# A change to a kernel

A Trainium2 kernel in Tile. Each change is traced through the code before it is run; then its result is given, and at the end why.

## The inputs

From the reference program:

~~~python
kernel_name = 'mk_xattn_ffn_d4_seqx_r8_94c0ba'
~~~

The reference program's inputs, by name, type and shape:

~~~text
x: float32 [32, 64, 128]
ctx_1024: float32 [32, 64, 128]
L0_xattn_ln1_g: float32 [128]
L0_xattn_ln1_b: float32 [128]
L0_xattn_ln2_g: float32 [128]
L0_xattn_ln2_b: float32 [128]
L0_xattn_Wq: float32 [128, 1024]
L0_xattn_Wkv: float32 [128, 2048]
L0_xattn_Wo: float32 [1024, 128]
L0_ffn_ln_gamma: float32 [128]
L0_ffn_ln_beta: float32 [128]
L0_ffn_fc1_q: int32 [128, 512]
L0_ffn_fc1_scales: float32 [1, 512]
L0_ffn_fc1_bias: float32 [512]
L0_ffn_fc2_q: int32 [512, 128]
L0_ffn_fc2_scales: float32 [4, 128]
L0_ffn_fc2_bias: float32 [128]
L1_xattn_Wq: float32 [128, 128]
L1_xattn_bq: float32 [128]
L1_xattn_Wk: float32 [128, 128]
L1_xattn_bk: float32 [128]
L1_xattn_Wv: float32 [128, 128]
L1_xattn_bv: float32 [128]
L1_xattn_Wo: float32 [128, 128]
L1_xattn_bo: float32 [128]
L1_ffn_w_r1: float32 [128, 32]
L1_ffn_b_r1: float32 [32]
L1_ffn_w_r2: float32 [32, 8]
L1_ffn_b_r2: float32 [8]
L1_ffn_w_h1: float32 [128, 32]
L1_ffn_b_h1: float32 [32]
L1_ffn_w_h2: float32 [32, 1]
L1_ffn_b_h2: float32 [1]
L1_ffn_expert_w1: float32 [8, 256, 64]
L1_ffn_expert_b1: float32 [8, 64]
L1_ffn_expert_w2: float32 [8, 64, 384]
L1_ffn_expert_b2: float32 [8, 384]
L1_ffn_w_s1: float32 [256, 64]
L1_ffn_b_s1: float32 [64]
L1_ffn_w_s2: float32 [64, 384]
L1_ffn_b_s2: float32 [384]
L1_ffn_shared_weight: float32 []
L1_ffn_w_f1: float32 [128, 256]
L1_ffn_b_f1: float32 [256]
L1_ffn_w_f2: float32 [256, 128]
L1_ffn_b_f2: float32 [128]
L1_ffn_integration_weight: float32 [128]
L1_ffn_mu: float32 [128]
L2_xattn_Wq: float32 [128, 128]
L2_xattn_bq: float32 [128]
L2_xattn_Wk: float32 [128, 128]
L2_xattn_bk: float32 [128]
L2_xattn_Wv: float32 [128, 128]
L2_xattn_bv: float32 [128]
L2_xattn_Wo: float32 [128, 128]
L2_xattn_bo: float32 [128]
L2_ffn_W_in: float32 [128, 512]
L2_ffn_b_in: float32 [512]
L2_ffn_W_out: float32 [512, 128]
L2_ffn_b_out: float32 [128]
L3_xattn_Wq: float32 [128, 128]
L3_xattn_bq: float32 [128]
L3_xattn_Wk: float32 [128, 128]
L3_xattn_bk: float32 [128]
L3_xattn_Wv: float32 [128, 128]
L3_xattn_bv: float32 [128]
L3_xattn_Wo: float32 [128, 128]
L3_xattn_bo: float32 [128]
L3_ffn_gate_w: float32 [8, 128]
L3_ffn_weight: float32 [8, 128, 128]
~~~

## The kernel

This version passes the check below.

~~~python
import math
from contextlib import ExitStack
from types import SimpleNamespace
import numpy as np
import concourse.bass as bass
import concourse.tile as tile
from concourse import bass_isa, mybir
from concourse._compat import with_exitstack
from concourse.masks import make_identity
F32 = mybir.dt.float32
I32 = mybir.dt.int32
AF = mybir.ActivationFunctionType
ALU = mybir.AluOpType
AX = mybir.AxisListType
P = 128
NT = 16
NG = 4
GT = 4
GN = GT * P
UT = 2
UN = UT * P
S = 64
EPS = 1e-5
NEG = -1.0e30
ROUND = 12582912.0
DT = 0.1
NE = 9
COLS = [
    ("L0_xattn_ln1_g", 1), ("L0_xattn_ln1_b", 1), ("L0_xattn_ln2_g", 1), ("L0_xattn_ln2_b", 1),
    ("L0_ffn_ln_gamma", 1), ("L0_ffn_ln_beta", 1), ("L0_ffn_fc1_bias", 4), ("L0_ffn_fc2_bias", 1),
    ("L1_xattn_bq", 1), ("L1_xattn_bk", 1), ("L1_xattn_bv", 1), ("L1_xattn_bo", 1),
    ("L1_ffn_b_r1", 1), ("L1_ffn_b_r2", 1), ("L1_ffn_b_h1", 1), ("L1_ffn_w_h2", 1), ("L1_ffn_b_h2", 1),
    ("L1_ffn_expert_b1", 4), ("L1_ffn_b_s1", 1), ("L1_ffn_expert_b2", 24), ("L1_ffn_b_s2", 3),
    ("L1_ffn_shared_weight", 1), ("L1_ffn_b_f1", 2), ("L1_ffn_b_f2", 1),
    ("L1_ffn_integration_weight", 1), ("L1_ffn_mu", 1),
    ("L2_xattn_bq", 1), ("L2_xattn_bk", 1), ("L2_xattn_bv", 1), ("L2_xattn_bo", 1),
    ("L2_ffn_b_in", 4), ("L2_ffn_b_out", 1),
    ("L3_xattn_bq", 1), ("L3_xattn_bk", 1), ("L3_xattn_bv", 1), ("L3_xattn_bo", 1),
]
COL_AT = {}
for _name, _n in COLS:
    COL_AT[_name] = sum(n for _, n in COLS[: len(COL_AT)])
NCOL = sum(n for _, n in COLS)
SINGLE = ("L1_ffn_b_h2", "L1_ffn_shared_weight")
def col(K, name, i=0):
    at = COL_AT[name] + i
    return K.cols[:, at : at + 1]
def wide(K, shape, name):
    return K.ps.tile(shape, F32, tag="wide", name=name, bufs=3)
def narrow(K, shape, name):
    return K.ps.tile(shape, F32, tag="narrow", name=name, bufs=2)
def ln_stats(K, pool, xg):
    nc = K.nc
    n = xg.shape[1]
    st = pool.tile([P, n, 6], F32, name="ln_st")
    mv = pool.tile([P, n, 2], F32, name="ln_mv")
    for t in range(n):
        nc.vector.bn_stats(st[:, t, :], xg[:, t, :])
        nc.vector.bn_aggr(mv[:, t, :], st[:, t, :])
    rs = pool.tile([P, n], F32, name="ln_rs")
    nc.vector.tensor_scalar(rs, mv[:, :, 1], EPS, None, ALU.add)
    rstd = pool.tile([P, n], F32, name="ln_rstd")
    nc.gpsimd.tensor_tensor(rstd, rs, K.neghalf.to_broadcast([P, n]), ALU.pow)
    return mv, rstd
def ln_twice(K, pool, mv, rstd):
    nc = K.nc
    v2 = pool.tile([P, GT], F32, name="ln_v2")
    nc.vector.tensor_tensor(v2, mv[:, :, 1], rstd, ALU.mult)
    nc.vector.tensor_tensor(v2, v2, rstd, ALU.mult)
    nc.vector.tensor_scalar(v2, v2, EPS, None, ALU.add)
    r2 = pool.tile([P, GT], F32, name="ln_r2")
    nc.gpsimd.tensor_tensor(r2, v2, K.neghalf.to_broadcast([P, GT]), ALU.pow)
    nc.vector.tensor_tensor(r2, r2, rstd, ALU.mult)
    return r2
def ln_apply(K, out, xg, mv, rstd):
    for t in range(xg.shape[1]):
        K.nc.vector.tensor_scalar(
            out[:, t, :], xg[:, t, :], mv[:, t, 0:1], rstd[:, t : t + 1], ALU.subtract, ALU.mult
        )
def normed(K, pool, xg, name):
    mv, rstd = ln_stats(K, pool, xg)
    xn = pool.tile(list(xg.shape), F32, name=name)
    ln_apply(K, xn, xg, mv, rstd)
    return xn
def turned(K, src, name):
    ps = narrow(K, [P, src.shape[1] * P], name)
    for t in range(src.shape[1]):
        K.nc.tensor.transpose(ps[:, t * P : (t + 1) * P], src[:, t, :], K.ident)
    return ps
def softmax(K, pool, src, mask, n, k, sub_engine, name):
    nc = K.nc
    e = pool.tile([P, n, k], F32, name=f"{name}_e")
    if mask is not None:
        nc.vector.tensor_tensor(e, src, mask.unsqueeze(1).to_broadcast([P, n, k]), ALU.add)
        src = e
    nm = pool.tile([P, n], F32, name=f"{name}_nm")
    nc.vector.tensor_reduce(nm, src, AX.X, ALU.max, negate=True)
    sub_engine.tensor_tensor(e, src, nm.unsqueeze(2).to_broadcast([P, n, k]), ALU.add)
    nc.scalar.activation(e, e, AF.Exp)
    rs = pool.tile([P, n], F32, name=f"{name}_rs")
    nc.vector.tensor_reduce(rs, e, AX.X, ALU.add)
    nc.vector.reciprocal(rs, rs)
    return e, rs
def bias_row(K, pool, terms, name):
    nc = K.nc
    ps = narrow(K, [P, P], f"{name}_ps")
    for i, (vec, mat) in enumerate(terms):
        nc.tensor.matmul(
            ps, vec.to_broadcast([P, P]), mat, start=(i == 0), stop=(i == len(terms) - 1)
        )
    row = pool.tile([P, P], F32, name=name)
    nc.vector.tensor_copy(row, ps)
    return row
def top2(K, pool, lg, below, name):
    nc = K.nc
    n = lg.shape[1]
    full = [P, n, 8]
    hots, tops = [], []
    for i in range(2):
        m = pool.tile([P, n], F32, name=f"{name}_m{i}")
        nc.vector.tensor_reduce(m, lg, AX.X, ALU.max)
        s = pool.tile(full, F32, name=f"{name}_s{i}")
        nc.vector.tensor_tensor(s, lg, m.unsqueeze(2).to_broadcast(full), ALU.is_equal)
        nc.vector.tensor_tensor(s, s, K.rank.unsqueeze(1).to_broadcast(full), ALU.mult)
        ms = pool.tile([P, n], F32, name=f"{name}_ms{i}")
        nc.vector.tensor_reduce(ms, s, AX.X, ALU.max)
        hot = pool.tile(full, F32, name=f"{name}_hot{i}")
        nc.vector.tensor_tensor(hot, s, ms.unsqueeze(2).to_broadcast(full), ALU.is_equal)
        if i == 0:
            rest = pool.tile(full, F32, name=f"{name}_rest")
            nc.vector.scalar_tensor_tensor(rest, hot, below, lg, ALU.mult, ALU.add)
            lg = rest
        hots.append(hot)
        tops.append(m)
    return hots, tops
def constants(K, pool):
    nc = K.nc
    K.ident = pool.tile([P, P], F32, name="ident")
    make_identity(nc, K.ident)
    K.neghalf = pool.tile([P, 1], F32, name="neghalf")
    nc.vector.memset(K.neghalf, -0.5)
    K.pair_mask = pool.tile([P, P], F32, name="pair_mask")
    nc.vector.memset(K.pair_mask, NEG)
    for b in range(2):
        nc.vector.memset(K.pair_mask[b * S : (b + 1) * S, b * S : (b + 1) * S], 0.0)
    K.causal = pool.tile([P, S], F32, name="causal")
    K.outside = pool.tile([P, S], F32, name="outside")
    nc.gpsimd.memset(K.causal, 0.0)
    nc.gpsimd.memset(K.outside, 0.0)
    for b in range(2):
        half = slice(b * S, (b + 1) * S)
        nc.gpsimd.affine_select(
            out=K.causal[half, :], in_=K.causal[half, :], compare_op=ALU.is_ge, fill=NEG,
            base=0, pattern=[[-1, S]], channel_multiplier=1,
        )
        for sign in (1, -1):
            nc.gpsimd.affine_select(
                out=K.outside[half, :], in_=K.outside[half, :], compare_op=ALU.is_ge, fill=1.0,
                base=16, pattern=[[-sign, S]], channel_multiplier=sign,
            )
    K.head = pool.tile([P, 16], F32, name="head")
    nc.gpsimd.memset(K.head, 1.0)
    nc.gpsimd.affine_select(
        out=K.head, in_=K.head, compare_op=ALU.is_ge, fill=0.0,
        base=0, pattern=[[-8, 16]], channel_multiplier=1,
    )
    nc.gpsimd.affine_select(
        out=K.head, in_=K.head, compare_op=ALU.is_ge, fill=0.0,
        base=7, pattern=[[8, 16]], channel_multiplier=-1,
    )
    K.parity = pool.tile([P, P], F32, name="parity")
    nc.vector.memset(K.parity, 0.0)
    by_head = K.parity.rearrange("p (j r d) -> p j r d", r=2, d=8)
    for r in range(2):
        nc.vector.memset(by_head[r * S : (r + 1) * S, :, r, :], 1.0)
    K.rank = pool.tile([P, 8], F32, name="rank")
    for e in range(8):
        nc.vector.memset(K.rank[:, e : e + 1], float(8 - e))
def context(K):
    K.ctxT = []
    for g in range(NG):
        ps = turned(K, K.ctx[g], "ctx_ps")
        ct = K.const.tile([P, GN], F32, name=f"ctxT{g}")
        K.nc.scalar.copy(ct, ps)
        K.ctxT.append(ct)
def l0_xattn(K):
    with (
        K.tc.tile_pool(name="l0x_g", bufs=2, reuse_waits="tile") as gp,
        K.tc.tile_pool(name="l0x_t", bufs=2, reuse_waits="tile") as tp,
    ):
        for g in range(NG):
            nc = K.nc
            xg = K.x[g]
            kv = gp.tile([P, 2 * GT, 2 * S], F32, name="kv")
            cn = normed(K, gp, K.ctx[g], "cn")
            ps = turned(K, cn, "cn_ps")
            nc.vector.tensor_scalar(
                kv[:, :, 0:S], ps.rearrange("p (b s) -> p b s", s=S),
                col(K, "L0_xattn_ln1_g"), col(K, "L0_xattn_ln1_b"), ALU.mult, ALU.add,
            )
            mv, rstd = ln_stats(K, gp, xg)
            r12 = ln_twice(K, gp, mv, rstd)
            lat = gp.tile([P, GT, P], F32, name="lat")
            ln_apply(K, lat, xg, mv, r12)
            ps = turned(K, lat, "lat_ps")
            nc.vector.tensor_scalar(
                kv[:, :, S : 2 * S], ps.rearrange("p (b s) -> p b s", s=S),
                col(K, "L0_xattn_ln2_g"), col(K, "L0_xattn_ln2_b"), ALU.mult, ALU.add,
            )
            for t in range(GT):
                l0_xattn_tile(K, tp, kv[:, 2 * t : 2 * t + 2, :], xg[:, t, :])
def l0_xattn_tile(K, tp, kv, x):
    nc = K.nc
    qT = tp.tile([P, 8, P], F32, name="qT")
    ps = wide(K, [P, 8, P], "q_ps")
    for c in range(8):
        nc.tensor.matmul(
            ps[:, c, :].rearrange("p (b s) -> p b s", s=S),
            K.Wq[:, c * P : (c + 1) * P], kv[:, :, S : 2 * S], start=True, stop=True,
        )
    nc.scalar.activation(qT, ps, AF.Copy, scale=1.0 / math.sqrt(64.0))
    kT = tp.tile([P, 8, 2 * P], F32, name="kT")
    kvf = kv.rearrange("p b s -> p (b s)")
    for hf in range(2):
        ps = wide(K, [P, 4, 2 * P], "k_ps")
        for j in range(4):
            c = hf * 4 + j
            nc.tensor.matmul(
                ps[:, j, :], K.Wkv[:, c * P : (c + 1) * P], kvf, start=True, stop=True
            )
        nc.scalar.copy(kT[:, hf * 4 : hf * 4 + 4, :], ps)
    vs = []
    for b in range(2):
        ps = wide(K, [P, 1024], "v_ps")
        for n in range(2):
            nc.tensor.matmul(
                ps[:, n * 512 : (n + 1) * 512], kv[:, b, :],
                K.Wkv[:, 1024 + n * 512 : 1024 + (n + 1) * 512], start=True, stop=True,
            )
        v = tp.tile([P, 1024], F32, name=f"v{b}")
        nc.vector.tensor_copy(v, ps)
        vs.append(v)
    o = tp.tile([P, 16, S], F32, name="o")
    for hf in range(2):
        ps = wide(K, [P, 2, 4, P], "s_ps")
        for j in range(4):
            for r in range(2):
                rows = slice(r * S, (r + 1) * S)
                for b in range(2):
                    nc.tensor.matmul(
                        ps[b * S : (b + 1) * S, r, j, :],
                        qT[rows, hf * 4 + j, b * S : (b + 1) * S],
                        kT[rows, hf * 4 + j, b * P : (b + 1) * P],
                        start=True, stop=True,
                    )
        e, rs = softmax(K, tp, ps.rearrange("p r j k -> p (r j) k"), None, 8, P, nc.vector, "s0")
        ps = wide(K, [P, 8, P], "p_ps")
        for i in range(8):
            nc.tensor.transpose(ps[:, i, :], e[:, i, :], K.ident)
        pT = tp.tile([P, 8, P], F32, name="pT")
        nc.scalar.copy(pT, ps)
        po = narrow(K, [P, 4, 2, S], "o_ps")
        for j in range(4):
            for r in range(2):
                h = (hf * 4 + j) * 2 + r
                for b in range(2):
                    nc.tensor.matmul(
                        po[b * S : (b + 1) * S, j, r, :],
                        pT[:, r * 4 + j, b * S : (b + 1) * S],
                        vs[b][:, h * S : (h + 1) * S],
                        start=True, stop=True,
                    )
        nc.vector.tensor_tensor(
            o[:, hf * 8 : hf * 8 + 8, :].rearrange("p (j r) d -> p j r d", r=2), po,
            rs.rearrange("p (r j) -> p j r", r=2).unsqueeze(3).to_broadcast([P, 4, 2, S]), ALU.mult,
        )
    ps = wide(K, [P, 8, P], "oT_ps")
    for c in range(8):
        nc.tensor.transpose(ps[:, c, :], o[:, 2 * c : 2 * c + 2, :].rearrange("p h d -> p (h d)"), K.ident)
    oT = tp.tile([P, 8, P], F32, name="oT")
    nc.scalar.copy(oT, ps)
    ps = narrow(K, [P, P], "wo_ps")
    for c in range(8):
        nc.tensor.matmul(ps, oT[:, c, :], K.Wo[:, c, :], start=(c == 0), stop=(c == 7))
    nc.vector.tensor_tensor(x, ps, x, ALU.add)
def l0_ffn(K):
    nc = K.nc
    with (
        K.tc.tile_pool(name="l0f_w", bufs=1, reuse_waits="tile") as wp,
        K.tc.tile_pool(name="l0f", bufs=2, reuse_waits="tile") as gp,
    ):
        w1 = wp.tile([P, 512], F32, name="w1")
        nc.vector.tensor_scalar(w1, K.fc1_q, -128.0, None, ALU.add)
        nc.vector.tensor_tensor(w1, w1, K.fc1_s, ALU.mult)
        w2 = wp.tile([P, 4, P], F32, name="w2")
        nc.vector.tensor_scalar(w2, K.fc2_q, -128.0, 0.5, ALU.add, ALU.mult)
        nc.vector.tensor_tensor(w2, w2, K.fc2_s, ALU.mult)
        b2 = bias_row(K, wp, [(col(K, "L0_ffn_fc2_bias"), K.ident)], "b2")
        nc.vector.tensor_scalar(b2, b2, 0.5, None, ALU.mult)
        for g in range(NG):
            xg = K.x[g]
            mv, rstd = ln_stats(K, gp, xg)
            r12 = ln_twice(K, gp, mv, rstd)
            xn = gp.tile([P, GT, P], F32, name="xn")
            ln_apply(K, xn, xg, mv, rstd)
            h = gp.tile([P, GT, P], F32, name="h")
            ln_apply(K, h, xg, mv, r12)
            ps = turned(K, h, "h_ps")
            hT = gp.tile([P, GN], F32, name="hT")
            nc.vector.tensor_scalar(
                hT, ps, col(K, "L0_ffn_ln_gamma"), col(K, "L0_ffn_ln_beta"), ALU.mult, ALU.add
            )
            yT = gp.tile([P, 4, GN], F32, name="yT")
            for c in range(4):
                ps = wide(K, [P, GN], "y_ps")
                nc.tensor.matmul(ps, w1[:, c * P : (c + 1) * P], hT, start=True, stop=True)
                nc.scalar.activation(yT[:, c, :], ps, AF.Silu, bias=col(K, "L0_ffn_fc1_bias", c))
            nc.gpsimd.tensor_tensor(xn, xn, b2.unsqueeze(1).to_broadcast([P, GT, P]), ALU.add)
            nc.gpsimd.tensor_tensor(xg, xg, xn, ALU.add)
            ps = narrow(K, [P, GT, P], "z_ps")
            for t in range(GT):
                for c in range(4):
                    nc.tensor.matmul(
                        ps[:, t, :], yT[:, c, t * P : (t + 1) * P], w2[:, c, :],
                        start=(c == 0), stop=(c == 3),
                    )
            nc.vector.tensor_tensor(xg, ps, xg, ALU.add)
def l1_xattn(K):
    nc = K.nc
    w = K.w["L1_xattn"]
    with (
        K.tc.tile_pool(name="l1x_w", bufs=1, reuse_waits="tile") as wp,
        K.tc.tile_pool(name="l1x", bufs=2, reuse_waits="tile") as gp,
    ):
        bo = bias_row(K, wp, [(col(K, "L1_xattn_bv"), w["Wo"]), (col(K, "L1_xattn_bo"), K.ident)], "l1_bo")
        for g in range(NG):
            xg = K.x[g]
            qn = normed(K, gp, xg, "qn")
            ps = turned(K, qn, "qn_ps")
            qnT = gp.tile([P, GN], F32, name="qnT")
            nc.scalar.copy(qnT, ps)
            ps = wide(K, [P, GN], "q1_ps")
            nc.tensor.matmul(ps, w["Wq"], qnT, start=True, stop=True)
            qT = gp.tile([P, GN], F32, name="q1T")
            nc.vector.tensor_scalar(
                qT, ps, col(K, "L1_xattn_bq"), 1.0 / math.sqrt(128.0), ALU.add, ALU.mult
            )
            ps = wide(K, [P, GN], "k1_ps")
            nc.tensor.matmul(ps, w["Wk"], K.ctxT[g], start=True, stop=True)
            kT = gp.tile([P, GN], F32, name="k1T")
            nc.scalar.activation(kT, ps, AF.Identity, bias=col(K, "L1_xattn_bk"))
            ps = wide(K, [P, GT, P], "v1_ps")
            for t in range(GT):
                nc.tensor.matmul(
                    ps[:, t, :], K.ctxT[g][:, t * P : (t + 1) * P], w["Wv"], start=True, stop=True
                )
            v = gp.tile([P, GT, P], F32, name="v1")
            nc.scalar.copy(v, ps)
            ps = narrow(K, [P, GT, P], "s1_ps")
            for t in range(GT):
                cols = slice(t * P, (t + 1) * P)
                nc.tensor.matmul(ps[:, t, :], qT[:, cols], kT[:, cols], start=True, stop=True)
            e, rs = softmax(K, gp, ps, K.pair_mask, GT, P, nc.vector, "s1")
            ps = turned(K, e, "p1_ps")
            pT = gp.tile([P, GN], F32, name="p1T")
            nc.scalar.copy(pT, ps)
            ps = narrow(K, [P, GT, P], "o1_ps")
            for t in range(GT):
                nc.tensor.matmul(ps[:, t, :], pT[:, t * P : (t + 1) * P], v[:, t, :], start=True, stop=True)
            o = gp.tile([P, GT, P], F32, name="o1")
            for t in range(GT):
                nc.vector.scalar_tensor_tensor(
                    o[:, t, :], ps[:, t, :], rs[:, t : t + 1], qn[:, t, :], ALU.mult, ALU.add
                )
            project(K, gp, o, w["Wo"], bo, xg)
def project(K, gp, o, wo, bo, xg):
    nc = K.nc
    ps = turned(K, o, "oT_ps")
    oT = gp.tile([P, GN], F32, name="prT")
    nc.scalar.copy(oT, ps)
    nc.gpsimd.tensor_tensor(xg, xg, bo.unsqueeze(1).to_broadcast([P, GT, P]), ALU.add)
    ps = narrow(K, [P, GT, P], "pr_ps")
    for t in range(GT):
        nc.tensor.matmul(ps[:, t, :], oT[:, t * P : (t + 1) * P], wo, start=True, stop=True)
    nc.vector.tensor_tensor(xg, ps, xg, ALU.add)
def l1_ffn(K):
    nc = K.nc
    with (
        K.tc.tile_pool(name="l1f_w", bufs=1, reuse_waits="tile") as wp,
        K.tc.tile_pool(name="l1f_s", bufs=2, reuse_waits="tile") as sp,
        K.tc.tile_pool(name="l1f_g", bufs=2, reuse_waits="tile") as gp,
        K.tc.tile_pool(name="l1f_e", bufs=2, reuse_waits="tile") as ep,
    ):
        C = SimpleNamespace(wp=wp, sp=sp, gp=gp, ep=ep)
        C.half = wp.tile([P, NCOL], F32, name="half_cols")
        nc.vector.tensor_scalar(C.half, K.cols, 0.5, None, ALU.mult)
        at = COL_AT["L1_ffn_shared_weight"]
        C.sw = wp.tile([P, 1], F32, name="sw")
        nc.scalar.activation(C.sw, C.half[:, at : at + 1], AF.Tanh)
        nc.vector.tensor_scalar(C.sw, C.sw, 0.5, 0.5, ALU.mult, ALU.add)
        C.rw = wp.tile([P, 1], F32, name="rw")
        nc.vector.tensor_scalar(C.rw, C.sw, -1.0, 1.0, ALU.mult, ALU.add)
        at = COL_AT["L1_ffn_b_r2"]
        C.br2 = bias_row(K, wp, [(K.cols[:, at : at + 1], K.ident)], "br2")
        for g in range(NG):
            for u in range(GT // UT):
                l1_ffn_unit(K, C, K.x[g][:, u * UT : (u + 1) * UT, :])
def l1_half(C, name, i=0):
    at = COL_AT[name] + i
    return C.half[:, at : at + 1]
def l1_expert(K, e):
    if e < 8:
        rows = slice((e % 2) * S, (e % 2) * S + S)
        return rows, e // 2, K.w2e[rows, e // 2, :], ("L1_ffn_expert_b2", 3 * e)
    rows = slice(0, S)
    return rows, 4, K.ws2[rows, :], ("L1_ffn_b_s2", 0)
def sum_experts(engine, t):
    engine.tensor_tensor(t[:, 0:4, :], t[:, 0:4, :], t[:, 4:8, :], ALU.add)
    engine.tensor_tensor(t[:, 0:2, :], t[:, 0:2, :], t[:, 2:4, :], ALU.add)
    engine.tensor_tensor(t[:, 0, :], t[:, 0, :], t[:, 1, :], ALU.add)
    engine.tensor_tensor(t[:, 0, :], t[:, 0, :], t[:, 8, :], ALU.add)
    return t[:, 0, :]
def l1_ffn_unit(K, C, xg):
    nc, sp, gp, ep = K.nc, C.sp, C.gp, C.ep
    xn = normed(K, gp, xg, "xf")
    ps = turned(K, xn, "xf_ps")
    xT = gp.tile([P, UN], F32, name="xT")
    nc.vector.tensor_copy(xT, ps)
    ps = narrow(K, [32, UN], "r_ps")
    nc.tensor.matmul(ps, K.w_r1, xT, start=True, stop=True)
    hr = gp.tile([32, UN], F32, name="hr")
    nc.scalar.activation(hr, ps, AF.Gelu, bias=col(K, "L1_ffn_b_r1")[0:32, :])
    ps = narrow(K, [P, UT, 8], "lg_ps")
    for t in range(UT):
        nc.tensor.matmul(ps[:, t, :], hr[:, t * P : (t + 1) * P], K.w_r2, start=True, stop=True)
    full = [P, UT, 8]
    lg = sp.tile(full, F32, name="lg")
    nc.vector.tensor_tensor(lg, ps, C.br2[:, 0:8].unsqueeze(1).to_broadcast(full), ALU.add)
    nm = sp.tile([P, UT], F32, name="lg_nm")
    nc.vector.tensor_reduce(nm, lg, AX.X, ALU.max, negate=True)
    nc.vector.tensor_tensor(lg, lg, nm.unsqueeze(2).to_broadcast(full), ALU.add)
    nc.scalar.activation(lg, lg, AF.Exp)
    (hot1, hot2), (p1, p2) = top2(K, sp, lg, -2.0, "rt")
    nc.vector.tensor_tensor(p1, p1, p2, ALU.add)
    nc.vector.reciprocal(p1, p1)
    nc.vector.tensor_scalar(p1, p1, C.rw, None, ALU.mult)
    nc.vector.tensor_tensor(hot1, hot1, hot2, ALU.add)
    nc.vector.tensor_tensor(hot1, hot1, lg, ALU.mult)
    wt = sp.tile([P, UT, NE], F32, name="wt")
    nc.vector.tensor_tensor(wt[:, :, 0:8], hot1, p1.unsqueeze(2).to_broadcast(full), ALU.mult)
    nc.vector.tensor_copy(wt[:, :, 8], C.sw.to_broadcast([P, UT]))
    wb = ep.tile([P, NE, UN], F32, name="wb")
    for e in range(NE):
        ps = narrow(K, [P, UN], "wb_ps")
        for t in range(UT):
            nc.tensor.matmul(
                ps[:, t * P : (t + 1) * P], wt[:, t, e : e + 1].to_broadcast([P, P]), K.ident,
                start=True, stop=True,
            )
        nc.scalar.copy(wb[:, e, :], ps)
    vT = None
    for it in range(2):
        hT = gp.tile([P, 5, UN], F32, name="hT")
        parts = [xT] if vT is None else [xT, vT]
        for c in range(5):
            m = P if c < 4 else S
            ps = narrow(K, [P, UN], "h1_ps")
            for k, part in enumerate(parts):
                w1 = K.w1e[:, k, c * P : (c + 1) * P] if c < 4 else K.ws1[:, k, :]
                nc.tensor.matmul(ps[:m, :], w1, part, start=(k == 0), stop=(k == len(parts) - 1))
            b1 = col(K, "L1_ffn_expert_b1", c) if c < 4 else col(K, "L1_ffn_b_s1")
            nc.scalar.activation(hT[:m, c, :], ps[:m, :], AF.Gelu, bias=b1[:m, :])
        ab = ep.tile([P, NE, UN], F32, name="ab")
        be = ep.tile([P, NE, UN], F32, name="be")
        tg = ep.tile([P, NE, UN], F32, name="tg")
        ta = ep.tile([P, NE, UN], F32, name="ta") if it else None
        for e in range(NE):
            rows, c, w2, (bias, at) = l1_expert(K, e)
            ps = wide(K, [P, 2, UN], "bg_ps")
            for i in range(2):
                nc.tensor.matmul(
                    ps[:, i, :], w2[:, (1 + i) * P : (2 + i) * P], hT[rows, c, :], start=True, stop=True
                )
            nc.vector.tensor_scalar(be[:, e, :], ps[:, 0, :], col(K, bias, at + 1), 0.0, ALU.add, ALU.max)
            nc.scalar.activation(ab[:, e, :], ps[:, 0, :], AF.Abs, bias=col(K, bias, at + 1))
            nc.scalar.activation(tg[:, e, :], ps[:, 1, :], AF.Tanh, bias=l1_half(C, bias, at + 2), scale=0.5)
            if it:
                ps = narrow(K, [P, UN], "a_ps")
                nc.tensor.matmul(ps, w2[:, 0:P], hT[rows, c, :], start=True, stop=True)
                nc.scalar.activation(ta[:, e, :], ps, AF.Tanh, bias=l1_half(C, bias, at), scale=0.5)
        nc.scalar.activation(ab, ab, AF.Exp, scale=-1.0)
        nc.scalar.activation(ab, ab, AF.Ln, bias=1.0)
        nc.vector.tensor_tensor(be, be, ab, ALU.add)
        err = gp.tile([P, UN], F32, name="err")
        nc.vector.tensor_scalar(err, xT, col(K, "L1_ffn_mu"), None, ALU.subtract)
        step = gp.tile([P, UN], F32, name="step")
        xnext = gp.tile([P, UN], F32, name="xnext")
        if it == 0:
            nc.vector.tensor_tensor(ab, be, wb, ALU.mult)
            nc.vector.scalar_tensor_tensor(tg, tg, 1.0, ab, ALU.add, ALU.mult)
            s2 = sum_experts(nc.vector, tg)
            nc.vector.tensor_tensor(step, s2, err, ALU.mult)
            nc.vector.scalar_tensor_tensor(xnext, step, -0.5 * DT, xT, ALU.mult, ALU.add)
            s1 = sum_experts(nc.gpsimd, ab)
            vT = gp.tile([P, UN], F32, name="vT")
            nc.vector.scalar_tensor_tensor(vT, s1, -1.0, err, ALU.mult, ALU.mult)
        else:
            nc.vector.scalar_tensor_tensor(tg, tg, 1.0, wb, ALU.add, ALU.mult)
            nc.vector.scalar_tensor_tensor(ta, ta, 1.0, tg, ALU.add, ALU.mult)
            nc.vector.tensor_tensor(be, be, tg, ALU.mult)
            s1 = sum_experts(nc.gpsimd, ta)
            s2 = sum_experts(nc.vector, be)
            nc.vector.tensor_tensor(step, s2, err, ALU.mult)
            nc.vector.scalar_tensor_tensor(xnext, step, -0.5 * DT, xT, ALU.mult, ALU.add)
            nc.vector.tensor_tensor(step, s1, vT, ALU.mult)
            nc.vector.scalar_tensor_tensor(xnext, step, 0.25 * DT, xnext, ALU.mult, ALU.add)
        ps = narrow(K, [32, UN], "h_ps")
        nc.tensor.matmul(ps, K.w_h1, xnext, start=True, stop=True)
        hh = gp.tile([32, UN], F32, name="hh")
        nc.scalar.activation(hh, ps, AF.Gelu, bias=col(K, "L1_ffn_b_h1")[0:32, :])
        ps = narrow(K, [P, UN], "halt_ps")
        nc.tensor.matmul(ps, col(K, "L1_ffn_w_h2")[0:32, :].to_broadcast([32, P]), hh, start=True, stop=True)
        halt = gp.tile([P, UN], F32, name="halt")
        nc.scalar.activation(halt, ps, AF.Tanh, bias=l1_half(C, "L1_ffn_b_h2"), scale=0.5)
        f1 = gp.tile([P, 2, UN], F32, name="f1")
        for c in range(2):
            ps = narrow(K, [P, UN], "f1_ps")
            nc.tensor.matmul(ps, K.w_f1[:, c * P : (c + 1) * P], xnext, start=True, stop=True)
            nc.scalar.activation(f1[:, c, :], ps, AF.Gelu, bias=col(K, "L1_ffn_b_f1", c))
        ps = narrow(K, [P, UN], "f2_ps")
        for c in range(2):
            nc.tensor.matmul(ps, K.w_f2[:, c, :], f1[:, c, :], start=(c == 0), stop=(c == 1))
        ref = gp.tile([P, UN], F32, name="ref")
        nc.vector.tensor_scalar(
            ref, ps, col(K, "L1_ffn_b_f2"), l1_half(C, "L1_ffn_integration_weight"), ALU.add, ALU.mult
        )
        nc.vector.scalar_tensor_tensor(ref, halt, 1.0, ref, ALU.add, ALU.mult)
        xi = gp.tile([P, UN], F32, name="xi")
        nc.vector.tensor_tensor(xi, xT, ref, ALU.add)
        xT = xi
    ps = narrow(K, [P, UT, P], "xo_ps")
    for t in range(UT):
        nc.tensor.transpose(ps[:, t, :], xT[:, t * P : (t + 1) * P], K.ident)
    nc.vector.tensor_tensor(xg, ps, xg, ALU.add)
def heads_xattn(K, block, mask):
    nc = K.nc
    w = K.w[f"{block}_xattn"]
    with (
        K.tc.tile_pool(name=f"{block}x_w", bufs=1, reuse_waits="tile") as wp,
        K.tc.tile_pool(name=f"{block}x", bufs=2, reuse_waits="tile") as gp,
        K.tc.tile_pool(name=f"{block}x_t", bufs=2, reuse_waits="tile") as tp,
    ):
        bo = bias_row(
            K, wp, [(col(K, f"{block}_xattn_bv"), w["Wo"]), (col(K, f"{block}_xattn_bo"), K.ident)], "hx_bo"
        )
        for g in range(NG):
            xg = K.x[g]
            qn = normed(K, gp, xg, "hqn")
            ps = turned(K, qn, "hqn_ps")
            qnT = gp.tile([P, GN], F32, name="hqnT")
            nc.scalar.copy(qnT, ps)
            ps = wide(K, [P, GN], "hq_ps")
            nc.tensor.matmul(ps, w["Wq"], qnT, start=True, stop=True)
            qT = gp.tile([P, GN], F32, name="hqT")
            nc.vector.tensor_scalar(
                qT, ps, col(K, f"{block}_xattn_bq"), 1.0 / math.sqrt(8.0), ALU.add, ALU.mult
            )
            ps = wide(K, [P, GN], "hk_ps")
            nc.tensor.matmul(ps, w["Wk"], K.ctxT[g], start=True, stop=True)
            kT = gp.tile([P, GN], F32, name="hkT")
            nc.scalar.activation(kT, ps, AF.Identity, bias=col(K, f"{block}_xattn_bk"))
            twice = gp.tile([P, 2 * GT, 2, S], F32, name="ctx2")
            nc.gpsimd.tensor_copy(
                twice,
                K.ctxT[g].rearrange("p (b s) -> p b s", s=S).unsqueeze(2).to_broadcast([P, 2 * GT, 2, S]),
            )
            vb = gp.tile([P, 2 * GT, P], F32, name="hvb")
            for hf in range(2):
                ps = narrow(K, [P, GT, P], "hv_ps")
                for i in range(GT):
                    both = twice[:, hf * GT + i, :, :].rearrange("p r s -> p (r s)")
                    nc.tensor.matmul(ps[:, i, :], both, w["Wv"], start=True, stop=True)
                nc.vector.tensor_tensor(
                    vb[:, hf * GT : (hf + 1) * GT, :], ps,
                    K.parity.unsqueeze(1).to_broadcast([P, GT, P]), ALU.mult,
                )
            o = gp.tile([P, GT, P], F32, name="ho")
            for t in range(GT):
                ps = wide(K, [P, 16, S], "hs_ps")
                for b in range(2):
                    cols = slice((2 * t + b) * S, (2 * t + b + 1) * S)
                    kb = tp.tile([P, 16, S], F32, name=f"kb{b}")
                    nc.gpsimd.tensor_tensor(
                        kb, kT[:, cols].unsqueeze(1).to_broadcast([P, 16, S]),
                        K.head.unsqueeze(2).to_broadcast([P, 16, S]), ALU.mult,
                    )
                    for n in range(2):
                        nc.tensor.matmul(
                            ps[b * S : (b + 1) * S, n * 8 : (n + 1) * 8, :], qT[:, cols],
                            kb[:, n * 8 : (n + 1) * 8, :], start=True, stop=True,
                        )
                e, rs = softmax(K, tp, ps, mask, 16, S, nc.vector, "hs")
                ps = wide(K, [P, 8, P], "hp_ps")
                for j in range(8):
                    nc.tensor.transpose(
                        ps[:, j, :], e[:, 2 * j : 2 * j + 2, :].rearrange("p h k -> p (h k)"), K.ident
                    )
                pT = tp.tile([P, 8, P], F32, name="hpT")
                nc.scalar.copy(pT, ps)
                po = narrow(K, [P, P], "ho_ps")
                for b in range(2):
                    for j in range(8):
                        nc.tensor.matmul(
                            po[b * S : (b + 1) * S, j * 16 : (j + 1) * 16],
                            pT[:, j, b * S : (b + 1) * S],
                            vb[:, 2 * t + b, j * 16 : (j + 1) * 16],
                            start=True, stop=True,
                        )
                nc.vector.tensor_tensor(
                    o[:, t, :].rearrange("p (h d) -> p h d", d=8),
                    po.rearrange("p (h d) -> p h d", d=8),
                    rs.unsqueeze(2).to_broadcast([P, 16, 8]), ALU.mult,
                )
            project(K, gp, o, w["Wo"], bo, xg)
def l2_xattn(K):
    heads_xattn(K, "L2", K.causal)
def l3_xattn(K):
    heads_xattn(K, "L3", K.outside)
def quantise(K, t, scale, inverse, top):
    nc = K.nc
    nc.vector.tensor_scalar(t, t, scale, ROUND, ALU.mult, ALU.add)
    nc.vector.tensor_scalar(t, t, ROUND, float(top), ALU.subtract, ALU.min)
    nc.vector.tensor_scalar(t, t, float(-top - 1), inverse, ALU.max, ALU.mult)
def scales(K, pool, amax, n, top, name):
    nc = K.nc
    nc.vector.tensor_scalar(amax, amax, 1e-8, None, ALU.max)
    sc = pool.tile([P, n], F32, name=f"{name}_sc")
    nc.vector.reciprocal(sc, amax)
    nc.vector.tensor_scalar(sc, sc, float(top), None, ALU.mult)
    inv = pool.tile([P, n], F32, name=f"{name}_inv")
    nc.vector.reciprocal(inv, sc)
    return sc, inv
def global_amax(K, pool, per_group, name):
    nc = K.nc
    one = pool.tile([P, 1], F32, name=f"{name}_one")
    nc.vector.tensor_reduce(one, per_group, AX.X, ALU.max)
    out = pool.tile([P, 1], F32, name=f"{name}_all")
    nc.gpsimd.partition_all_reduce(out, one, P, bass_isa.ReduceOp.max)
    return out
def l2_ffn(K):
    nc = K.nc
    with (
        K.tc.tile_pool(name="l2f_w", bufs=1, reuse_waits="tile") as wp,
        K.tc.tile_pool(name="l2f", bufs=2, reuse_waits="tile") as gp,
    ):
        for t, name in ((K.W_inT, "wi"), (K.W_out, "wo")):
            amax = wp.tile([P, 4], F32, name=f"{name}_amax")
            nc.vector.tensor_reduce(amax, t, AX.X, ALU.max, apply_absolute_value=True)
            sc, inv = scales(K, wp, amax, 4, 127, name)
            for c in range(4):
                quantise(K, t[:, c, :], sc[:, c : c + 1], inv[:, c : c + 1], 127)
        w_in = wp.tile([P, 512], F32, name="w_in")
        ps = narrow(K, [P, 512], "wi_ps")
        for c in range(4):
            nc.tensor.transpose(ps[:, c * P : (c + 1) * P], K.W_inT[:, c, :], K.ident)
        nc.vector.tensor_copy(w_in, ps)
        bo = bias_row(K, wp, [(col(K, "L2_ffn_b_out"), K.ident)], "l2_bo")
        am = wp.tile([P, NG], F32, name="x_am")
        xns = []
        for g in range(NG):
            mv, rstd = ln_stats(K, gp, K.x[g])
            xn = wp.tile([P, GT, P], F32, name=f"l2_xn{g}")
            ln_apply(K, xn, K.x[g], mv, rstd)
            nc.vector.tensor_reduce(am[:, g : g + 1], xn, AX.XY, ALU.max, apply_absolute_value=True)
            nc.gpsimd.tensor_tensor(K.x[g], K.x[g], bo.unsqueeze(1).to_broadcast([P, GT, P]), ALU.add)
            xns.append(xn)
        sc, inv = scales(K, wp, global_amax(K, wp, am, "x"), 1, 32767, "x")
        am = wp.tile([P, NG], F32, name="h_am")
        hs = []
        for g in range(NG):
            quantise(K, xns[g], sc, inv, 32767)
            ps = turned(K, xns[g], "xq_ps")
            xT = gp.tile([P, GN], F32, name="xqT")
            nc.scalar.copy(xT, ps)
            h = wp.tile([P, 4, GN], F32, name=f"l2_h{g}")
            for c in range(4):
                ps = wide(K, [P, GN], "l2h_ps")
                nc.tensor.matmul(ps, w_in[:, c * P : (c + 1) * P], xT, start=True, stop=True)
                nc.scalar.activation(h[:, c, :], ps, AF.Gelu, bias=col(K, "L2_ffn_b_in", c))
            nc.vector.tensor_reduce(am[:, g : g + 1], h, AX.XY, ALU.max, apply_absolute_value=True)
            hs.append(h)
        sc, inv = scales(K, wp, global_amax(K, wp, am, "h"), 1, 32767, "h")
        for g in range(NG):
            ps = narrow(K, [P, GT, P], "l2o_ps")
            quantise(K, hs[g], sc, inv, 32767)
            for t in range(GT):
                for c in range(4):
                    nc.tensor.matmul(
                        ps[:, t, :], hs[g][:, c, t * P : (t + 1) * P], K.W_out[:, c, :],
                        start=(c == 0), stop=(c == 3),
                    )
            nc.vector.tensor_tensor(K.x[g], ps, K.x[g], ALU.add)
def l3_ffn(K):
    nc = K.nc
    full = [P, GT, 8]
    with (
        K.tc.tile_pool(name="l3f", bufs=2, reuse_waits="tile") as gp,
        K.tc.tile_pool(name="l3f_t", bufs=2, reuse_waits="tile") as tp,
    ):
        for g in range(NG):
            xg = K.x[g]
            xn = normed(K, gp, xg, "l3_xn")
            ps = turned(K, xn, "l3_ps")
            xT = gp.tile([P, GN], F32, name="l3_xT")
            nc.scalar.copy(xT, ps)
            ps = narrow(K, full, "l3_lg")
            for t in range(GT):
                nc.tensor.matmul(ps[:, t, :], xT[:, t * P : (t + 1) * P], K.gate, start=True, stop=True)
            lg = gp.tile(full, F32, name="l3_lgs")
            nc.vector.tensor_copy(lg, ps)
            (hot1, hot2), (m1, m2) = top2(K, gp, lg, NEG, "l3t")
            e2 = gp.tile([P, GT], F32, name="l3_e2")
            nc.vector.tensor_tensor(e2, m2, m1, ALU.subtract)
            nc.scalar.activation(e2, e2, AF.Exp)
            den = gp.tile([P, GT], F32, name="l3_den")
            nc.vector.tensor_scalar(den, e2, 1.0, None, ALU.add)
            nc.vector.reciprocal(den, den)
            nc.vector.tensor_tensor(hot2, hot2, e2.unsqueeze(2).to_broadcast(full), ALU.mult)
            nc.vector.tensor_tensor(hot1, hot1, hot2, ALU.add)
            nc.vector.tensor_tensor(hot1, hot1, den.unsqueeze(2).to_broadcast(full), ALU.mult)
            for t in range(GT):
                ps = wide(K, [P, 8, P], "l3_eo")
                for n in range(2):
                    nc.tensor.matmul(
                        ps[:, n * 4 : (n + 1) * 4, :].rearrange("p e h -> p (e h)"),
                        xT[:, t * P : (t + 1) * P], K.W3[:, n * 512 : (n + 1) * 512], start=True, stop=True,
                    )
                y = tp.tile([P, 8, P], F32, name="l3_y")
                nc.vector.tensor_tensor(
                    y, ps, hot1[:, t, :].unsqueeze(2).to_broadcast([P, 8, P]), ALU.mult
                )
                nc.gpsimd.tensor_tensor(y[:, 0:4, :], y[:, 0:4, :], y[:, 4:8, :], ALU.add)
                nc.gpsimd.tensor_tensor(y[:, 0:2, :], y[:, 0:2, :], y[:, 2:4, :], ALU.add)
                nc.vector.tensor_tensor(y[:, 0, :], y[:, 0, :], y[:, 1, :], ALU.add)
                nc.vector.tensor_tensor(xg[:, t, :], xg[:, t, :], y[:, 0, :], ALU.add)
FIRST = [l0_xattn, l0_ffn]
LATER = [l1_xattn, l1_ffn, l2_xattn, l2_ffn, l3_xattn, l3_ffn]
@with_exitstack
def fused_kernel(ctx: ExitStack, tc: tile.TileContext, ins: dict, out: bass.AP):
    nc = tc.nc
    K = SimpleNamespace(nc=nc, tc=tc, w={})
    const = K.const = ctx.enter_context(tc.tile_pool(name="const", bufs=1))
    K.ps = ctx.enter_context(tc.tile_pool(name="ps", bufs=2, space=bass.MemoryType.PSUM))
    def load(pool, name, shape, src, dt=F32):
        t = pool.tile(shape, dt, name=name)
        nc.sync.dma_start(t, src)
        return t
    def tokens(ap, g):
        return ap[g * GN : (g + 1) * GN, :].rearrange("(t p) d -> p t d", p=P)
    K.x = [None] * NG
    K.ctx = [None] * NG
    with tc.tile_pool(name="first", bufs=1) as first:
        K.x[0] = load(const, "x0", [P, GT, P], tokens(ins["x"], 0))
        K.ctx[0] = load(first, "ctx0", [P, GT, P], tokens(ins["ctx_1024"], 0))
        K.cols = load(const, "cols", [P, NCOL], ins["cols"])
        K.Wq = load(first, "Wq", [P, 1024], ins["L0_xattn_Wq"])
        K.Wkv = load(first, "Wkv", [P, 2048], ins["L0_xattn_Wkv"])
        K.Wo = load(first, "Wo", [P, 8, P], ins["L0_xattn_Wo"].rearrange("(c p) d -> p c d", p=P))
        for g in range(1, NG):
            K.x[g] = load(const, f"x{g}", [P, GT, P], tokens(ins["x"], g))
            K.ctx[g] = load(first, f"ctx{g}", [P, GT, P], tokens(ins["ctx_1024"], g))
        K.fc1_q = load(first, "fc1_q", [P, 512], ins["L0_ffn_fc1_q"], I32)
        K.fc1_s = load(first, "fc1_s", [P, 512], ins["L0_ffn_fc1_scales"].partition_broadcast(P))
        K.fc2_q = load(first, "fc2_q", [P, 4, P], ins["L0_ffn_fc2_q"].rearrange("(c p) d -> p c d", p=P), I32)
        K.fc2_s = load(first, "fc2_s", [P, 4, P], ins["L0_ffn_fc2_scales"].partition_broadcast(P))
        def attention(block):
            K.w[f"{block}_xattn"] = {
                n: load(const, f"{block}_{n}", [P, P], ins[f"{block}_xattn_{n}"]) for n in ("Wq", "Wk", "Wv", "Wo")
            }
        def chunks(ap):
            return ap.rearrange("(c p) n -> p c n", p=P)
        attention("L1")
        K.w_r1 = load(const, "w_r1", [P, 32], ins["L1_ffn_w_r1"])
        K.w_r2 = load(const, "w_r2", [32, 8], ins["L1_ffn_w_r2"])
        K.w1e = load(const, "w1e", [P, 2, 512], chunks(ins["L1_ffn_expert_w1"]))
        K.ws1 = load(const, "ws1", [P, 2, S], chunks(ins["L1_ffn_w_s1"]))
        K.w2e = load(const, "w2e", [P, 4, 384], chunks(ins["L1_ffn_expert_w2"]))
        K.ws2 = load(const, "ws2", [S, 384], ins["L1_ffn_w_s2"])
        K.w_h1 = load(const, "w_h1", [P, 32], ins["L1_ffn_w_h1"])
        K.w_f1 = load(const, "w_f1", [P, 256], ins["L1_ffn_w_f1"])
        K.w_f2 = load(const, "w_f2", [P, 2, P], chunks(ins["L1_ffn_w_f2"]))
        attention("L2")
        K.W_inT = load(const, "W_inT", [P, 4, P], chunks(ins["L2_ffn_W_in"]))
        K.W_out = load(const, "W_out", [P, 4, P], chunks(ins["L2_ffn_W_out"]))
        attention("L3")
        K.gate = load(const, "gate", [P, 8], ins["L3_ffn_gate_w"])
        K.W3 = load(const, "W3", [P, 1024], ins["L3_ffn_weight"])
        constants(K, const)
        context(K)
        for layer in FIRST:
            layer(K)
    for layer in LATER:
        layer(K)
    for g in range(NG):
        nc.sync.dma_start(tokens(out, g), K.x[g])
def _arranged(inputs):
    a = {k: np.asarray(v) for k, v in inputs.items()}
    rows = []
    for name, n in COLS:
        v = a[name].reshape(-1)
        if name in SINGLE:
            v = np.broadcast_to(v, (P,))
        full = np.zeros((n * P,), np.float32)
        full[: v.size] = v
        rows.append(full.reshape(n, P))
    out = {"cols": np.concatenate(rows).T}
    for name in ("x", "ctx_1024"):
        out[name] = a[name].reshape(NT * P, P)
    for name in (
        "L0_xattn_Wq", "L0_xattn_Wkv", "L0_xattn_Wo", "L0_ffn_fc1_q", "L0_ffn_fc2_q", "L0_ffn_fc2_scales",
        "L1_ffn_w_r1", "L1_ffn_w_r2", "L1_ffn_w_s1", "L1_ffn_w_s2", "L1_ffn_w_h1", "L1_ffn_w_f1", "L1_ffn_w_f2",
        "L2_ffn_W_out",
    ):
        out[name] = a[name]
    out["L0_ffn_fc1_scales"] = a["L0_ffn_fc1_scales"].reshape(-1)
    for block in ("L1", "L2", "L3"):
        for n in ("Wq", "Wk", "Wv", "Wo"):
            out[f"{block}_xattn_{n}"] = a[f"{block}_xattn_{n}"].T
    out["L1_ffn_expert_w1"] = a["L1_ffn_expert_w1"].transpose(1, 0, 2).reshape(2 * P, 512)
    out["L1_ffn_expert_w2"] = a["L1_ffn_expert_w2"].reshape(512, 384)
    out["L2_ffn_W_in"] = a["L2_ffn_W_in"].T
    out["L3_ffn_gate_w"] = a["L3_ffn_gate_w"].T
    out["L3_ffn_weight"] = a["L3_ffn_weight"].transpose(1, 0, 2).reshape(P, 8 * P)
    return {k: np.ascontiguousarray(v) for k, v in out.items()}
def kernel(**inputs):
    import concourse.bacc as _bacc
    from concourse.bass_utils import run_bass_kernel_spmd as _run
    nc = _bacc.Bacc("TRN2", target_bir_lowering=False, num_devices=1)
    arrays = {f"in_{k}": v for k, v in _arranged(inputs).items()}
    ins = {
        k[3:]: nc.dram_tensor(k, v.shape, mybir.dt.from_np(v.dtype), kind="ExternalInput").ap()
        for k, v in arrays.items()
    }
    out = nc.dram_tensor("out", (NT * P, P), F32, kind="ExternalOutput").ap()
    with tile.TileContext(nc) as tc:
        fused_kernel(tc, ins, out)
    r = _run(nc, [arrays], core_ids=[0])
    return r.results[0]["out"].reshape(32, S, P)
~~~

## The check

Each version is built for the chip and then run in the instruction-level simulator with its race detector on. The run must end, and the outputs must be finite and agree with the reference within bounds. A version can fail by a data race, a semaphore race, a deadlock, NaN or inf, wrong values, a read of memory that it has not written, or a refusal by the build. The simulator fills memory that was never written with NaN and refuses most reads of bytes that still belong to an earlier tile. Tile gives a tile its slot at its first write; tiles of one tag take their slots in the order in which the code first writes them, while other ready work may be reordered; a deadlock over slots is found when the kernel is built. The race detector takes semaphore waits and drains, with what follows from them, as order. Queue order serves between TensorE's matmuls and transposes, except in the row-tile case below; on another engine it does not order a compute instruction's write after an earlier compute instruction's read, whatever the distance. It also counts as data races, when nothing orders them, two engines on one PSUM bank and 32-partition quadrant, reads included; two matmuls from different row tiles of one tiling mode into one bank and quadrant; and two Pool instructions in which different Q7 cores both read or both write the same 16 partitions, the cores being counted from each operand's start partition. A wait on an engine's compute instruction covers its earlier compute instructions. Most reads of SBUF or PSUM bytes last written under another tensor's name are refused, padding included.

## Change 1, to the kernel above

~~~diff
--- before.py
+++ after.py
@@ -49,6 +49,22 @@
     return K.ps.tile(shape, F32, tag="wide", name=name, bufs=3)
 def narrow(K, shape, name):
     return K.ps.tile(shape, F32, tag="narrow", name=name, bufs=2)
+def interleave(units, depth=2):
+    units = iter(units)
+    running = []
+    while True:
+        while len(running) < depth:
+            unit = next(units, None)
+            if unit is None:
+                break
+            running.append(unit)
+            if next(unit, StopIteration) is StopIteration:
+                running.remove(unit)
+        if not running:
+            return
+        for unit in list(running):
+            if next(unit, StopIteration) is StopIteration:
+                running.remove(unit)
 def ln_stats(K, pool, xg):
     nc = K.nc
     n = xg.shape[1]
@@ -188,29 +204,32 @@
         K.tc.tile_pool(name="l0x_g", bufs=2, reuse_waits="tile") as gp,
         K.tc.tile_pool(name="l0x_t", bufs=2, reuse_waits="tile") as tp,
     ):
-        for g in range(NG):
-            nc = K.nc
-            xg = K.x[g]
-            kv = gp.tile([P, 2 * GT, 2 * S], F32, name="kv")
-            cn = normed(K, gp, K.ctx[g], "cn")
-            ps = turned(K, cn, "cn_ps")
-            nc.vector.tensor_scalar(
-                kv[:, :, 0:S], ps.rearrange("p (b s) -> p b s", s=S),
-                col(K, "L0_xattn_ln1_g"), col(K, "L0_xattn_ln1_b"), ALU.mult, ALU.add,
-            )
-            mv, rstd = ln_stats(K, gp, xg)
-            r12 = ln_twice(K, gp, mv, rstd)
-            lat = gp.tile([P, GT, P], F32, name="lat")
-            ln_apply(K, lat, xg, mv, r12)
-            ps = turned(K, lat, "lat_ps")
-            nc.vector.tensor_scalar(
-                kv[:, :, S : 2 * S], ps.rearrange("p (b s) -> p b s", s=S),
-                col(K, "L0_xattn_ln2_g"), col(K, "L0_xattn_ln2_b"), ALU.mult, ALU.add,
-            )
-            for t in range(GT):
-                l0_xattn_tile(K, tp, kv[:, 2 * t : 2 * t + 2, :], xg[:, t, :])
-def l0_xattn_tile(K, tp, kv, x):
-    nc = K.nc
+        interleave(l0_xattn_tile(K, gp, tp, g, t) for g in range(NG) for t in range(GT))
+def l0_xattn_inputs(K, gp, g):
+    nc = K.nc
+    xg = K.x[g]
+    kv = gp.tile([P, 2 * GT, 2 * S], F32, name="kv")
+    cn = normed(K, gp, K.ctx[g], "cn")
+    ps = turned(K, cn, "cn_ps")
+    nc.vector.tensor_scalar(
+        kv[:, :, 0:S], ps.rearrange("p (b s) -> p b s", s=S),
+        col(K, "L0_xattn_ln1_g"), col(K, "L0_xattn_ln1_b"), ALU.mult, ALU.add,
+    )
+    mv, rstd = ln_stats(K, gp, xg)
+    r12 = ln_twice(K, gp, mv, rstd)
+    lat = gp.tile([P, GT, P], F32, name="lat")
+    ln_apply(K, lat, xg, mv, r12)
+    ps = turned(K, lat, "lat_ps")
+    nc.vector.tensor_scalar(
+        kv[:, :, S : 2 * S], ps.rearrange("p (b s) -> p b s", s=S),
+        col(K, "L0_xattn_ln2_g"), col(K, "L0_xattn_ln2_b"), ALU.mult, ALU.add,
+    )
+    return kv
+def l0_xattn_tile(K, gp, tp, g, t):
+    nc = K.nc
+    if t == 0:
+        K.kv = l0_xattn_inputs(K, gp, g)
+    kv, x = K.kv[:, 2 * t : 2 * t + 2, :], K.x[g][:, t, :]
     qT = tp.tile([P, 8, P], F32, name="qT")
     ps = wide(K, [P, 8, P], "q_ps")
     for c in range(8):
@@ -240,6 +259,7 @@
         v = tp.tile([P, 1024], F32, name=f"v{b}")
         nc.vector.tensor_copy(v, ps)
         vs.append(v)
+    yield
     o = tp.tile([P, 16, S], F32, name="o")
     for hf in range(2):
         ps = wide(K, [P, 2, 4, P], "s_ps")
@@ -254,11 +274,13 @@
                         start=True, stop=True,
                     )
         e, rs = softmax(K, tp, ps.rearrange("p r j k -> p (r j) k"), None, 8, P, nc.vector, "s0")
+        yield
         ps = wide(K, [P, 8, P], "p_ps")
         for i in range(8):
             nc.tensor.transpose(ps[:, i, :], e[:, i, :], K.ident)
         pT = tp.tile([P, 8, P], F32, name="pT")
         nc.scalar.copy(pT, ps)
+        yield
         po = narrow(K, [P, 4, 2, S], "o_ps")
         for j in range(4):
             for r in range(2):
@@ -274,11 +296,13 @@
             o[:, hf * 8 : hf * 8 + 8, :].rearrange("p (j r) d -> p j r d", r=2), po,
             rs.rearrange("p (r j) -> p j r", r=2).unsqueeze(3).to_broadcast([P, 4, 2, S]), ALU.mult,
         )
+    yield
     ps = wide(K, [P, 8, P], "oT_ps")
     for c in range(8):
         nc.tensor.transpose(ps[:, c, :], o[:, 2 * c : 2 * c + 2, :].rearrange("p h d -> p (h d)"), K.ident)
     oT = tp.tile([P, 8, P], F32, name="oT")
     nc.scalar.copy(oT, ps)
+    yield
     ps = narrow(K, [P, P], "wo_ps")
     for c in range(8):
         nc.tensor.matmul(ps, oT[:, c, :], K.Wo[:, c, :], start=(c == 0), stop=(c == 7))
@@ -402,9 +426,9 @@
         nc.vector.tensor_scalar(C.rw, C.sw, -1.0, 1.0, ALU.mult, ALU.add)
         at = COL_AT["L1_ffn_b_r2"]
         C.br2 = bias_row(K, wp, [(K.cols[:, at : at + 1], K.ident)], "br2")
-        for g in range(NG):
-            for u in range(GT // UT):
-                l1_ffn_unit(K, C, K.x[g][:, u * UT : (u + 1) * UT, :])
+        interleave(
+            l1_ffn_unit(K, C, K.x[g][:, u * UT : (u + 1) * UT, :]) for g in range(NG) for u in range(GT // UT)
+        )
 def l1_half(C, name, i=0):
     at = COL_AT[name] + i
     return C.half[:, at : at + 1]
@@ -458,6 +482,7 @@
                 start=True, stop=True,
             )
         nc.scalar.copy(wb[:, e, :], ps)
+    yield
     vT = None
     for it in range(2):
         hT = gp.tile([P, 5, UN], F32, name="hT")
@@ -470,6 +495,7 @@
                 nc.tensor.matmul(ps[:m, :], w1, part, start=(k == 0), stop=(k == len(parts) - 1))
             b1 = col(K, "L1_ffn_expert_b1", c) if c < 4 else col(K, "L1_ffn_b_s1")
             nc.scalar.activation(hT[:m, c, :], ps[:m, :], AF.Gelu, bias=b1[:m, :])
+        yield
         ab = ep.tile([P, NE, UN], F32, name="ab")
         be = ep.tile([P, NE, UN], F32, name="be")
         tg = ep.tile([P, NE, UN], F32, name="tg")
@@ -488,6 +514,7 @@
                 ps = narrow(K, [P, UN], "a_ps")
                 nc.tensor.matmul(ps, w2[:, 0:P], hT[rows, c, :], start=True, stop=True)
                 nc.scalar.activation(ta[:, e, :], ps, AF.Tanh, bias=l1_half(C, bias, at), scale=0.5)
+        yield
         nc.scalar.activation(ab, ab, AF.Exp, scale=-1.0)
         nc.scalar.activation(ab, ab, AF.Ln, bias=1.0)
         nc.vector.tensor_tensor(be, be, ab, ALU.add)
@@ -514,6 +541,7 @@
             nc.vector.scalar_tensor_tensor(xnext, step, -0.5 * DT, xT, ALU.mult, ALU.add)
             nc.vector.tensor_tensor(step, s1, vT, ALU.mult)
             nc.vector.scalar_tensor_tensor(xnext, step, 0.25 * DT, xnext, ALU.mult, ALU.add)
+        yield
         ps = narrow(K, [32, UN], "h_ps")
         nc.tensor.matmul(ps, K.w_h1, xnext, start=True, stop=True)
         hh = gp.tile([32, UN], F32, name="hh")
@@ -538,6 +566,7 @@
         xi = gp.tile([P, UN], F32, name="xi")
         nc.vector.tensor_tensor(xi, xT, ref, ALU.add)
         xT = xi
+        yield
     ps = narrow(K, [P, UT, P], "xo_ps")
     for t in range(UT):
         nc.tensor.transpose(ps[:, t, :], xT[:, t * P : (t + 1) * P], K.ident)
~~~

### Trace

1. The diff, in order.
   - `interleave` is new: a Python driver that holds up to two generators and steps them in turn. It touches no buffer.
   - `l0_xattn` now feeds 16 units to it. The input code moves to `l0_xattn_inputs` (`kv`, `cn`, `lat`, LN tiles in `l0x_g`, bufs=2; `narrow`).
   - `l0_xattn_tile` takes `kv` through `K.kv`, set at t == 0, and gets five `yield` statements. It uses `l0x_t` (bufs=2), `wide` (3) and `narrow` (2).
   - `l1_ffn` feeds 8 units to `interleave`.
   - `l1_ffn_unit` gets a `yield` after `wb`, then four in each trip of `it`: after `hT`, after the tanh loop, after `xnext`, after `xT = xi`. It uses `l1f_s`, `l1f_g` and `l1f_e`, all bufs=2.

2. The driver's order. At the start `running` is empty, so unit 0 runs its first segment, then unit 1 its first. Each later round runs one segment of each. Both units have the same number of segments, so both end in the same `for` over `list(running)`. The refill then starts units 2 and 3. A yielded value is None, which is not `StopIteration`, so no unit is dropped early. The units therefore run in pairs (0,1), (2,3), up to (14,15) in layer 0 and (6,7) in the expert layer. The call sits inside the `with`, so every unit ends before its pools close.

3. Can `K.kv` name the wrong group? In group g the pairs are t = (0,1) and (2,3). Unit t=0 sets `K.kv` in its first segment, and t=1 reads it right after. Each unit binds `kv` and `x` before its first yield. Groups never share a pair, so `K.kv` is right for t = 2, 3 too. LN statistics of `K.x[g]` are traced before the first `nc.vector.tensor_tensor(x, ps, x, ALU.add)` of that group. This closes.

4. Layer 0 slots, pair (A, B). `qT`, `kT`, `v0`, `v1` and `o` are made once per unit, so A and B fill two slots each. The next pair's copies follow the last reads by A and B in the code. For `s0_e` the order is A0, B0, A1, B1. A1 needs A0's slot, and A0's last readers are the transposes `nc.tensor.transpose(ps[:, i, :], e[:, i, :], K.ident)`, a segment earlier. For `s0_rs`, A0 is last read by the multiply into `o`, which stands before A's hf=1 softmax in the same segment. B0 likewise precedes B1. For `pT`, A0 is read by `po` before A1 is written. All these tags turn over.

5. Layer 0 PSUM. A `wide` tile is at most 8·128·4 = 4096 bytes, two banks, so three take six. `narrow` takes two. That is 8 banks, as before. Is a PSUM tile held over a yield? `s_ps` is read by the max and the add inside `softmax` before the yield, and `p_ps` is copied to `pT` before the next. `po` is made after the yield and consumed in its segment, and so is `wo_ps`. None is held over a yield. In the score matmuls r=0 lies in one 2 KiB bank and r=1 in the next (r stride 512 fp32), so different row tiles keep to separate banks.

6. Expert layer, tiles made once per unit, among them `xT`, `wb`, `vT`, `ta`, `wt`. With A and B live they need two slots, and each tag has two. `wt` is consumed in the first segment. `vT` of A is written at it=0 and read at it=1, with only B's between. The next pair's come after both last reads. These close.

7. Tiles made in each trip: first writes go A0, B0, A1, B1.
   - `hT`: A0 is last read in the gate segment of it=0, before A1.
   - `ab`, `be`, `tg`: A0 is consumed by the `step` and `vT` lines of it=0. A1 comes two segments later.
   - `err`, `step`, `xnext`: `xnext` A0 is read in the following segment by `w_h1` and `w_f1`, and that precedes A1.
   - `hh`, `halt`, `f1`, `ref`: local to one segment.

8. `xi` remains. The lines are `xi = gp.tile([P, UN], F32, name="xi")`, `nc.vector.tensor_tensor(xi, xT, ref, ALU.add)`, `xT = xi`. Who reads it? Throughout it=1, `xT` is the `xi` of it=0: the w1 matmuls, `err`, the `xnext` update, and last this same add. So the instruction that first writes `xi` A1 also reads `xi` A0.

9. Slots of `xi` by hand in `l1f_g`, bufs=2:
   - A, it=0: `xi` A0 takes slot 0.
   - B, it=0: `xi` B0 takes slot 1.
   - A, it=1: the add needs a slot for `xi` A1. Slot 0 is released only after all readers of A0 are done, and this add is one. Slot 1 is released only after B's it=1 add, which reads B0 and writes `xi` B1.
   B1's first write comes after A1's in the tag's order, and it also lacks a slot. Could either add go first by reordering? First writes of one tag keep code order, and both slots are occupied anyway.

10. Did the earlier form fit? One unit at a time wrote A0 to slot 0 and A1 to slot 1. The add released A0. Then A1 was read by the final transposes while B0 could take slot 0. Two slots sufficed for one unit in flight, and two units in flight need a third at A1. No line in the diff alters `bufs` of `l1f_g`, nor gives `xi` another tag. `xT` from the first segment is a separate name and tag and lends no slot.

11. Can another fault come first? Pool sizes are unchanged by the diff, so no new space demand appears, and no operand, engine or shape changes. Values in layer 0 keep their dataflow by step 3. The slot cycle does not depend on timing: the first pair of the expert layer meets it on every schedule, when the build assigns slots. The simulator would not be reached.

12. Weighing: layer 0's interleaving holds up. The expert layer's `xi` needs three live tiles in two slots, with the add that would free a slot waiting for that slot. The forecast is a deadlock over slots, found at the build.

Verdict before the run: it deadlocks (chance of passing: 3 in 100).

### Result

The version deadlocked.

~~~text
DeadlockException: Deadlock detected!
Tile xf_5254 (needed by I-5255, InstTensorScalarPtr from kernel.py::93) is waiting for a slot of tag 'xf' (without tag= or offset=, a tile's tag is its name) of pool 'l1f_g' (bufs=2); all of that tag's slots are held by xf_4518, xf_4614.
Tile ln_mv_5981 (needed by I-5983, InstBNStatsAggregate from kernel.py::75) is waiting for a slot of tag 'ln_mv' (without tag= or offset=, a tile's tag is its name) of pool 'l1f_g' (bufs=2); all of that tag's slots are held by ln_mv_5245, ln_mv_5341.
Tile xi_4475 (needed by I-4476, InstTensorTensor from kernel.py::567) is waiting for a slot of tag 'xi' (without tag= or offset=, a tile's tag is its name) of pool 'l1f_g' (bufs=2); all of that tag's slots are held by xi_4173, xi_4196.
If the tiles on a line above must be live at the same time, raise bufs= for their tag or give some of them another tag.
  line 874, in kernel: with tile.TileContext(nc) as tc:
~~~

## Trying a fix

Step 9 found this fault. In the message, xi_4475 is `xi` A1, and xi_4173 and xi_4196 are A0 and B0 in the two slots of tag 'xi' in 'l1f_g'. The repair tried here supplies the third slot that step 10 counts.

~~~diff
--- before.py
+++ after.py
@@ -564,5 +564,5 @@
         )
         nc.vector.scalar_tensor_tensor(ref, halt, 1.0, ref, ALU.add, ALU.mult)
-        xi = gp.tile([P, UN], F32, name="xi")
+        xi = gp.tile([P, UN], F32, name="xi", bufs=3)
         nc.vector.tensor_tensor(xi, xT, ref, ALU.add)
         xT = xi
~~~

With three slots A1 starts beside A0 and B0; its add frees A0 for B1, whose add frees B0. The next pair takes that slot, then those released by the final transposes. The cost is 1 KiB per partition, with roughly 176 of 208 KiB counted in use. The 'xf' and 'ln_mv' lines name later units and look like knock-on waits. A race hidden behind the build failure is the remaining risk, judged small. Chance of passing: 92 in 100.

The patched version passed the check.

The run confirms that three `xi` slots suffice for two units in flight: the build completes and the simulated outputs pass. It does not show the 176 KiB estimate to be exact, and the patched version was not run on a chip. The patch cures the fault for the check. It gives up no overlap and no line of the change, only 1 KiB per partition.

## Why change 1 failed

The rule is the check's: a tile takes its slot at its first write, and tiles of one tag are first written in code order. A slot is released only after every access to its tile, so an instruction that reads the old tile and first writes the new one needs both slots at once. Before the change one unit ran at a time, and two slots held that unit's two `xi` tiles. After it, A0 and B0 hold both slots when A1's add needs one, as the message reports.

On a chip. The build stops while the instructions are being ordered, so no program exists and nothing reaches a chip.

The trace in hindsight. The trace's forecast was right, and by the real cause. Steps 8 and 9 decided it.

Step 7 is false in one count: "A1 comes two segments later". The `ab`, `be` and `tg` of the first trip are consumed in the segment ending after `xnext`; the `halt`/`xi` segment and the `hT` segment follow, and the new tiles are made in the one after, three segments later. Its conclusion stands.

The patched version keeps both uses of `interleave` and changes only the `xi` tag, and it passes, so the conclusions of steps 3 to 7 hold for this check.

To carry over. When units of a loop body are interleaved, count for each tag the tiles live across all units in flight, and look first for a tile carried from trip to trip (`xT = xi`), whose next first write also reads the previous tile: two units then need more than two slots.
